# A change to a kernel

A Trainium2 kernel in raw Bass. Each change is traced through the code before it is run; then its result is given, and at the end why.

## The inputs

From the reference program:

~~~python
kernel_name = 'mk_gnn_ffn_d4_gnn_r32_3b1894'
~~~

The reference program's inputs, by name, type and shape:

~~~text
x: float32 [256, 768]
src: int32 [8192]
dst: int32 [8192]
edge_type_34: int32 [8192]
L0_gnn_W1: float32 [768, 6144]
L0_gnn_a_src1: float32 [8, 768]
L0_gnn_a_dst1: float32 [8, 768]
L0_gnn_b1: float32 [6144]
L0_gnn_W2: float32 [6144, 768]
L0_gnn_a_src2: float32 [1, 768]
L0_gnn_a_dst2: float32 [1, 768]
L0_gnn_b2: float32 [768]
L0_ffn_fc1_w: float32 [96, 768]
L0_ffn_fc1_b: float32 [96]
L0_ffn_fc2_w: float32 [768, 96]
L0_ffn_fc2_b: float32 [768]
L0_ffn_gate_pair: float32 [6, 2, 768]
L0_ffn_atom_in_w: float32 [5, 96, 768]
L0_ffn_atom_in_b: float32 [5, 96]
L0_ffn_atom_out_w: float32 [5, 768, 96]
L0_ffn_atom_out_b: float32 [5, 768]
L0_ffn_balance_bias: float32 [6, 2]
L1_gnn_W1: float32 [768, 6144]
L1_gnn_a_src1: float32 [8, 768]
L1_gnn_a_dst1: float32 [8, 768]
L1_gnn_b1: float32 [6144]
L1_gnn_W2: float32 [6144, 768]
L1_gnn_a_src2: float32 [1, 768]
L1_gnn_a_dst2: float32 [1, 768]
L1_gnn_b2: float32 [768]
L1_ffn_W1: float32 [512, 768]
L1_ffn_b1: float32 [512]
L1_ffn_W2: float32 [768, 512]
L1_ffn_b2: float32 [768]
L1_ffn_Wo: float32 [768, 768]
L1_ffn_bo: float32 [768]
L1_ffn_gamma: float32 [768]
L1_ffn_beta: float32 [768]
L2_gnn_W: float32 [768, 768]
L2_gnn_b: float32 [768]
L2_ffn_router_w: float32 [768, 8]
L2_ffn_router_b: float32 [8]
L2_ffn_w1: float32 [8, 768, 64]
L2_ffn_w2: float32 [8, 768, 64]
L2_ffn_w3: float32 [8, 64, 768]
L3_gnn_W_rel: float32 [34, 768, 768]
L3_gnn_W_root: float32 [768, 768]
L3_gnn_b_rgcn: float32 [768]
L3_gnn_W_gcn: float32 [768, 768]
L3_gnn_b_gcn: float32 [768]
L3_ffn_Wr: float32 [768, 8]
L3_ffn_br: float32 [8]
L3_ffn_W1: float32 [8, 768, 96]
L3_ffn_b1: float32 [8, 96]
L3_ffn_W2: float32 [8, 96, 768]
L3_ffn_b2: float32 [8, 768]
L3_ffn_ln_g: float32 [768]
L3_ffn_ln_b: float32 [768]
~~~

## The kernel

This version passes the check below. Parts that the changes do not touch are left out, as marked.

~~~python
from contextlib import ExitStack, contextmanager
import numpy as np
import concourse.bass as bass
from concourse import mybir
FP32 = mybir.dt.float32
BF16 = mybir.dt.bfloat16
FP32R = mybir.dt.float32r
INT32 = mybir.dt.int32
UINT32 = mybir.dt.uint32
ALU = mybir.AluOpType
ACT = mybir.ActivationFunctionType
AX = mybir.AxisListType
P = 128
N = 256
M = N // P
D = 768
K = D // P
E = 8192
ET = E // P
G = 4
RING = 3
HEADS = 8
REL = 34
HALF = D // 2
NONE = -1.0e30
LN_EPS = 1e-5
# ... lines 27 to 32 stand in the diff
EXP3, HID3 = 8, 96
class Steps:
    def __init__(self, eng, sem):
        self.eng, self.sem, self.base, self.n = eng, sem, 0, 0
    def __call__(self, ins):
        ins.then_inc(self.sem, 1)
        self.n += 1
        self.eng.wait_ge(self.sem, self.base + self.n)
    @contextmanager
    def loop(self, first, last, each):
        before = self.n
        with self.eng.Fori(first, last) as i:
            self.base, self.n = (i - first) * each + before, 0
            yield i
            assert self.n == each, self.n
        self.base, self.n = 0, before + (last - first) * each
def gnn_ffn_kernel(nc, t):
    ctx = ExitStack()
    with ctx:
        def sb(name, shape, dt=FP32):
            return ctx.enter_context(nc.sbuf_tensor(name, shape, dt))
        def sem(name):
            return ctx.enter_context(nc.semaphore(name))
        w_in = sb("w_in", [P, 2, 3, D])
# ... lines 57 to 59 left out
        xT_hi = sb("xT_hi", [P, K, N], FP32R)
        xT_lo = sb("xT_lo", [P, K, N], FP32R)
# ... lines 62 to 64 left out
        hid_lo = sb("hid_lo", [P, K, N], FP32R)
        z_b = sb("z_b", [P, K, N])
        h_sb = z_b[:, :, :].rearrange("p (m a) n -> p m (a n)", m=M)
# ... lines 68 to 76 stand in the diff
        hbias_bc = sb("hbias_bc", [P, D])
        b1c = sb("b1c", [P, 2, HEADS * K])
        sbias = sb("sbias", [P, 16])
        ident = sb("ident", [P, P])
        ones = sb("ones", [P, P])
        tril = sb("tril", [P, P])
        zero = sb("zero", [P, 512], BF16)
        zrow = sb("zrow", [P, N])
        iota = sb("iota", [P, N], BF16)
# ... lines 86 to 88 left out
        edge_f = sb("edge_f", [P, 3, ET])
        key = sb("key", [P, ET])
# ... lines 91 to 101 left out
        cnt = sb("cnt", [P, 2, M, N])
# ... lines 103 to 109 left out
        ct = scores_b
        prob = sb("prob", [P, M, N])
        alpha = sb("alpha", [P, M, N])
        aT_hi = sb("aT_hi", [P, M, N], FP32R)
        aT_lo = sb("aT_lo", [P, M, N], FP32R)
        small = sb("small", [P, 8])
# ... lines 116 to 127 left out
        rw_hi = sb("rw_hi", [P, K * 8], FP32R)
        rw_lo = sb("rw_lo", [P, K * 8], FP32R)
        rb = sb("rb", [P, 8])
# ... lines 131 to 140 stand in the diff
        cells = table.rearrange("r (n o) -> (r n) o", o=1)
        key_rows = nc.dram_tensor("key_rows", (ET // G, G * P), FP32, kind="Internal").ap()
        w_full = [sem("w_full_0"), sem("w_full_1")]
        w_row = [sem("w_row_0"), sem("w_row_1")]
        w_high = [sem("w_high_0"), sem("w_high_1")]
        w_low = [sem("w_low_0"), sem("w_low_1")]
        w_used = sem("w_used")
        ld_x, ld_edge, ld_const = sem("ld_x"), sem("ld_edge"), sem("ld_const")
        ld_a, ld_bias = sem("ld_a"), sem("ld_bias")
        ld_mid, ld_gate = sem("ld_mid"), sem("ld_gate")
        ld_ct = [sem("ld_ct0"), sem("ld_ct1")]
        zeroed, cleared = sem("zeroed"), sem("cleared")
        dve_step, pool_step, act_step = sem("dve_step"), sem("pool_step"), sem("act_step")
        consts = sem("consts")
        e_hot, e_used, e_cnt, e_mask = sem("e_hot"), sem("e_used"), sem("e_cnt"), sem("e_mask")
        b_same, b_first = sem("b_same"), sem("b_first")
        key_made, key_turned, key_kept, key_put, ld_key = [sem(s) for s in ("key_made", "key_turned", "key_kept", "key_put", "ld_key")]
        b_taken, b_turn, e_added = sem("b_taken"), sem("b_turn"), sem("e_added")
        e_cntT, e_deg, e_std, e_dinv = sem("e_cntT"), sem("e_deg"), sem("e_std"), sem("e_dinv")
        e_cntT_high, e_cntT_low = sem("e_cntT_high"), sem("e_cntT_low")
        seeded = sem("seeded")
        ln_var, ln_std, ln_xn, ln_t, ln_high, ln_low = [sem("ln_" + s) for s in ("var", "std", "xn", "t", "high", "low")]
        h_mm, h_kept, h_high, h_low = sem("h_mm"), sem("h_kept"), sem("h_high"), sem("h_low")
        scored, src_row, masked, exped, normed = [sem(s) for s in ("scored", "src_row", "masked", "exped", "normed")]
        aT_mm, aT_high, aT_low = sem("aT_mm"), sem("aT_high"), sem("aT_low")
        hid_high, hid_low = sem("hid_high"), sem("hid_low")
        att_mm, z_kept, z_neg, z_exp, elu = sem("att_mm"), sem("z_kept"), sem("z_neg"), sem("z_exp"), sem("elu")
        sum_mm, att2_mm, out_ready = sem("sum_mm"), sem("att2_mm"), sem("out_ready")
        f_mm = [sem(f"ffn{s}_mm") for s in range(4)]
        f_act = [sem(f"ffn{s}_act") for s in range(4)]
        f_dve = [sem(f"ffn{s}_dve") for s in range(4)]
# ... lines 172 to 181 stand in the diff
        SHAPES = {C_FFN0: (P, (3, 3), (ATOMS + 1) * FH), C_FFN0 + 1: (FH + 1, (3, 3), D), C_FFN1: (P, (3, 3), INNER),
                  C_FFN1 + 1: (P, (3, 1), D), C_FFN2: (P, (3, 3), INNER), C_FFN2 + 1: (P, (3, 3), INNER),
                  C_FFN2 + 2: (P, (3, 1), D), C_FFN3 + 1: (HID3 + 1, (3, 3), D), C_FFN3 + 2: (HID3 + 1, (1, 1), D)}
# ... lines 185 to 191 stand in the diff
        def flat(ap):
            return ap.rearrange("p a b -> p (a b)")
        NODE_BANKS = [[(3, 0, 512, 0), (5, 0, 256, 512)], [(6, 0, 512, 0), (7, 0, 256, 512)]]
        SUM_BANKS = [[(0, 0, 512, 0), (2, 0, 256, 512)], [(1, 0, 512, 0), (2, 256, 512, 512)]]
        TURNED = [(1, 2, 3), (2, 5, 4), (0, 1, 2), (2, 5, 4), (0, 1, 2), (0, 1, 2), (3, 4, 5), (4, 6, 7), (0, 1, 2)]
        SUMMED = [(0, SUM_BANKS[0][1]), (1, SUM_BANKS[1][1]), (0, SUM_BANKS[0][0]), (1, SUM_BANKS[1][0])]
# ... lines 198 to 204 stand in the diff
        def _(sp):
            sp.dma_start(x_sb[:, :, :], row_tiles(t["x"], P)).then_inc(ld_x, 16)
            for j, name in enumerate(("src", "dst", "edge_type_34")):
                sp.dma_start(edge_i[:, j, :], t[name]).then_inc(ld_edge, 16)
            def load(n, dram, shape=WHOLE):
                rows_, tiles, cols = shape
                even = rows_ - rows_ % 16
                for p in range(2):
                    part = row_tiles(dram, rows_)[:, p * tiles[0]:p * tiles[0] + tiles[p], :]
                    sp.wait_ge(w_high[p], n)
                    sp.wait_ge(w_low[p], n)
                    sp.dma_start(w_in[0:even, p, 0:tiles[p], 0:cols], part[0:even]).then_inc(w_full[p], 16)
                    if even < rows_:
                        sp.dma_start(w_in[even:rows_, p, 0:tiles[p], 0:cols], part[even:rows_]).then_inc(w_row[p], 16)
            def load_chunk(c, dram):
                load(nth(c), dram, SHAPES.get(c, WHOLE))
            def load_key(b):
                sp.wait_ge(b_same, b)
                sp.dma_start(flat(key_row[:, :, :]), key_rows[bass.ds(b, 1), :].rearrange("a n -> (a n)").partition_broadcast(P)).then_inc(ld_key, 16)
# ... lines 224 to 259 left out
        def _(pool):
            step = Steps(pool, pool_step)
            pool.memset(zrow[:, :], 0.0).then_inc(zeroed, 1)
            pool.memset(ones[:, :], 1.0).then_inc(consts, 1)
            pool.memset(zero[:, :], 0.0).then_inc(consts, 1)
            pool.memset(hat[:, :], 1.0).then_inc(w_used, 2)
            pool.memset(first[:, :], 0.0).then_inc(b_taken, 1)
            for p in range(2):
                pool.memset(small[:, p:p + 1], 0.0).then_inc(w_high[p], 1)
                pool.memset(small[:, 2 + p:3 + p], 0.0).then_inc(w_low[p], 1)
            step(pool.memset(ident[:, :], 0.0))
            step(pool.memset(tril[:, :], DUPLICATE + 1.0))
            pool.affine_select(out=ident[:, :], in_=ident[:, :], compare_op=ALU.not_equal, fill=1.0, base=0,
                               pattern=[[-1, P]], channel_multiplier=1).then_inc(consts, 1)
            pool.affine_select(out=tril[:, :], in_=tril[:, :], compare_op=ALU.is_gt, fill=1.0, base=0,
                               pattern=[[-1, P]], channel_multiplier=1).then_inc(consts, 1)
            pool.iota(iota[:, :], pattern=[[1, N]], base=0, channel_multiplier=0,
# ... lines 277 to 282 stand in the diff
                pool.wait_ge(e_added, b * (16 * G) + 16)
                pool.wait_ge(b_first, b + 1)
                pool.tensor_tensor(value[:, :], first[:, :], ones[:, 0:G], ALU.mult)
                step(pool.tensor_tensor(row_f[:, :], spill[:, bass.ds(b * G, G)], again[:, :], ALU.mult))
# ... lines 287 to 290 left out
            def add(b, g):
                pool.wait_ge(e_added, b * (16 * G) + (16 * g + 16))
                pool.sem_inc(b_turn, 1)
                pool.indirect_dma_start(
                    out=cells, out_offset=bass.IndirectOffsetOnAxis(ap=row_i[:, g:g + 1], axis=0),
                    in_=value[:, g:g + 1], in_offset=None, compute_op=ALU.add).then_inc(e_added, 16)
# ... lines 297 to 300 left out
            pool.wait_ge(consts, NCONST)
            step(pool.tensor_copy(dump_i[:, :], pcol[:, :]))
            pool.wait_ge(cleared, 16)
            pool.indirect_dma_start(
                out=cells, out_offset=bass.IndirectOffsetOnAxis(ap=dump_i[:, :], axis=0),
# ... lines 306 to 311 stand in the diff
                return pe.matmul(out, lhsT, rhs, start=start, stop=stop, **kw)
            def mm3(outs, lhsT, start, stop, **kw):
                for a in range(2):
                    for out, rhs in outs:
                        for b in range(2 - a):
                            last = mm(out, lhsT[a], rhs[b], start and a + b == 0, stop and a == 1, **kw)
                return last
            def part(hi, lo, *idx):
                return hi[idx], lo[idx]
            def weights(n):
                for p in range(2):
                    pe.wait_ge(w_low[p], n + 1)
            def chunk(c):
                weights(nth(c))
            def seed(banks):
                for b in banks:
                    last = mm(bank[b][:, :], zero[:, 0:P], zero[:, :], True, False, skip_group_check=True)
                return last
            def transposed(i):
                for m in range(M):
                    pe.wait_ge(ln_xn, 2 * i + m + 1)
                    for j in range(3):
                        for k in (2 * j, 2 * j + 1):
                            last = pe.transpose(bank[TURNED[i][j]][:, (k % 2) * N + m * P:(k % 2) * N + (m + 1) * P],
                                                xn[:, m, k * P:(k + 1) * P], ident[:, :])
                        if m == M - 1:
                            last.then_inc(ln_t, 1)
            def pair(mark, before, k):
                if k % 2 == 0:
                    pe.wait_ge(mark, before + k // 2 + 1)
            def nodes(m, banks, lhs, rhs, mark=None, before=0):
                n = len(lhs)
                for k in range(n):
                    if mark is not None:
                        pair(mark, before, k)
                    last = mm3([(bank[b][:, c0:c1], rhs(k, o, o + c1 - c0)) for (b, c0, c1, o) in banks[m]],
                               lhs[k], k == 0, k == n - 1)
                return last
            def add(m, lhs, rhs, end=False, mark=None, before=0):
                n = len(lhs)
                for k in range(n):
                    if mark is not None:
                        pair(mark, before, k)
                    last = mm3([(bank[b][:, c0:c1], rhs(k, o, o + c1 - c0)) for (b, c0, c1, o) in SUM_BANKS[m]],
                               lhs[k], False, end and k == n - 1, skip_group_check=True)
                return last
            def node_tile(hi, lo, m, ks):
                return [(hi[:, k, m * P:(m + 1) * P], lo[:, k, m * P:(m + 1) * P]) for k in range(ks)]
            def of_w(half, rows_=P):
                return lambda k, c0, c1: (w_hi[0:rows_, half, k, c0:c1], w_lo[0:rows_, half, k, c0:c1])
            def of_h(sm, c0, c1):
                return h_hi[:, sm, c0:c1], h_lo[:, sm, c0:c1]
# ... lines 364 to 377 left out
            def gat(layer, between=lambda: None):
                c0, n0, b0 = C_GAT[layer], NTH_GAT[layer], layer * HEADS
# ... lines 380 to 394 left out
                def down(h, n, i0, i1):
                    for i in range(i0, i1):
# ... lines 397 to 401 left out
                        last = mm3([(bank[b][:, c0_:c1], of_w(1)(k, o, o + c1 - c0_)) for (b, c0_, c1, o) in SUM_BANKS[m]],
                                   part(hid_hi, hid_lo, slice(0, P), k, slice(m * P, (m + 1) * P)), False,
                                   False, skip_group_check=True)
# ... lines 405 to 448 left out
                for m in range(M):
                    nodes(m, NODE_BANKS, [part(aT_hi, aT_lo, slice(0, P), sm, slice(m * P, (m + 1) * P)) for sm in range(M)],
                          of_h).then_inc(att2_mm, 1)
            pe.wait_ge(consts, NCONST)
            seed((0,)).then_inc(e_used, RING)
            transposed(0)
# ... lines 455 to 465 stand in the diff
                    for a in range(RING):
# ... lines 467 to 473 stand in the diff
            for k in range(K):
                pair(ln_low, 3, k)
                last = mm3([(bank[3][0:NCLS, 0:ATOMS * FH], of_w(0)(k, FH, (ATOMS + 1) * FH))],
                           part(xT_hi, xT_lo, slice(0, P), k, slice(0, NCLS)), k == 0, k == K - 1)
            last.then_inc(f_mm[0], 1)
            for k in range(K):
                last = mm3([(bank[4][0:FH, 0:N], part(xT_hi, xT_lo, slice(0, P), k))], of_w(0)(k, 0, FH), k == 0, k == K - 1)
            last.then_inc(w_used, 1)
# ... lines 482 to 490 left out
            mm(bank[5][0:FH + 1, 0:2 * NCLS], ones[0:NCLS, 0:FH + 1], flat(wdiag[:, :, :])).then_inc(f_mm[0], 1)
# ... lines 492 to 494 left out
            nodes(0, NODE_BANKS, [hid0[0]] + [(ZT[0][:, d * P:(d + 1) * P], ZT[1][:, d * P:(d + 1) * P]) for d in range(ATOMS)],
                  of_w(1, FH + 1)).then_inc(f_mm[0], 1)
            pe.wait_ge(e_cntT_low, 1)
            nodes(1, NODE_BANKS, [hid0[1]], of_w(1, FH + 1)).then_inc(w_used, 1)
# ... lines 499 to 517 left out
            def gcn(s, half, c):
                chunk(c)
                nodes(0, NODE_BANKS, node_tile(xT_hi, xT_lo, 0, K), of_w(half), ln_low, 12 + 9 * s).then_inc(g_mm, 1)
                nodes(1, NODE_BANKS, node_tile(xT_hi, xT_lo, 1, K), of_w(half)).then_inc(w_used, 1)
                pe.wait_ge(e_cntT_low, 1)
                pe.wait_ge(g_low, 2 * s + 2)
                for m in range(M):
                    nodes(m, NODE_BANKS, [part(cntT_hi, cntT_lo, slice(0, P), sm, slice(m * P, (m + 1) * P)) for sm in range(M)],
                          of_h).then_inc(g_out, 1)
            def router(s):
# ... lines 528 to 534 left out
                last.then_inc(f_mm[s], 1)
# ... lines 536 to 539 left out
            for half, banks in ((0, (3, 4)), (1, (5, 7))):
                chunk(C_FFN2 + half)
                for m, b in enumerate(banks):
                    for k in range(K):
# ... lines 544 to 549 stand in the diff
                    for m in range(M):
                        last = pe.transpose(bank[3 + j][:, (k % 2) * N + m * P:(k % 2) * N + (m + 1) * P],
                                            flat(neg_b[:, 2 * m:2 * m + 2, :])[:, k * P:(k + 1) * P], ident[:, :])
                last.then_inc(f_mm[2], 1)
            chunk(C_FFN2 + 2)
# ... lines 555 to 603 stand in the diff
                    for m in range(M):
                        last = pe.transpose(bank[3 + j][0:HID3 + 1, (e % 2) * N + m * P:(e % 2) * N + (m + 1) * P],
                                            ge[:, m, e, :], ident[:, :])
                last.then_inc(f_mm[3], 1)
            pe.wait_ge(f_dve[3], 7)
            chunk(C_FFN3 + 1)
# ... lines 610 to 616 stand in the diff
            act.dma_start(bias_bc[:, :], t["L0_gnn_b2"].partition_broadcast(P)).then_inc(ld_bias, 16)
            act.dma_start(b1c[:, 0, :], t["L0_gnn_b1"]).then_inc(ld_const, 16)
            act.dma_start(b1c[:, 1, :], t["L1_gnn_b1"]).then_inc(ld_const, 16)
# ... lines 620 to 623 left out
            def row_bc(out, dram, mark):
                act.dma_start(out, dram.partition_broadcast(P)).then_inc(mark, 16)
            def load_heads(layer, h):
                for j, a in enumerate(("a_src1", "a_dst1")):
                    row_bc(a_bc[:, j, :], t[f"L{layer}_gnn_{a}"][bass.ds(h, 1), :].rearrange("a n -> (a n)"), ld_a)
            def load_last(layer):
                for j, a in enumerate(("a_src2", "a_dst2")):
                    row_bc(a_bc[:, j, :], t[f"L{layer}_gnn_{a}"][0, :], ld_a)
# ... lines 632 to 648 stand in the diff
                    deviations[0] += 1
                    act.wait_ge(ln_var, deviations[0])
                    keep(std[:, m:m + 1], mv[:, m, 1:2], ln_std, ACT.Sqrt, bias=LN_EPS)
            def transposed(i):
                for j in range(3):
                    act.wait_ge(ln_t, 3 * i + j + 1)
                    keep(flat(xT_hi[:, 2 * j:2 * j + 2, :]), bank[TURNED[i][j]][:, :], ln_high)
# ... lines 656 to 662 left out
            def gat(layer, after):
                c0, n0, b0 = C_GAT[layer], NTH_GAT[layer], layer * HEADS
                def head(h, ahead, first_head=False, last_head=False):
                    u = h + 9 * layer
                    for m, banks in ((0, (5, 6)), (1, (3, 4))):
                        if m == 0:
                            act.wait_ge(h_mm, h + (HEADS * layer + 1))
                        else:
                            act.wait_ge(w_used, h * 2 + used(c0))
# ... lines 672 to 770 left out
            def gcn(s, c):
                act.wait_ge(e_dinv, 1)
                for m in range(M):
                    act.wait_ge(*((g_mm, s + 1) if m == 0 else (w_used, used(c))))
                    for out, mark in ((h_sb, g_kept), (h_hi, g_high)):
                        for (b, c0, c1, o) in NODE_BANKS[m]:
                            keep(out[:, m, o:o + c1 - c0], bank[b][:, c0:c1], mark, scale=dinv[:, m:m + 1])
# ... lines 778 to 790 left out
            act.wait_ge(w_used, used(C_FFN2))
# ... lines 792 to 794 left out
            for j in range(2):
                act.wait_ge(f_mm[2], 2 + j)
                keep(flat(hid_hi[:, 2 * j:2 * j + 2, :]), bank[3 + j][:, :], f_act[2])
            high_chunk(C_ROOT)
            for m in range(M):
                act.wait_ge(*((f_mm[2], 4) if m == 0 else (w_used, used(C_FFN2 + 2))))
# ... lines 801 to 804 left out
            keep(h_hi[:, :, :], xn[:, :, :], x_high)
            act.wait_ge(e_added, 16 * ET + 16)
            def load_counts(r, half):
                act.dma_start(ct[:, half, :, :], table[bass.ds(r * N, N), :].rearrange("(m p) n -> p m n", p=P))\
# ... lines 809 to 823 stand in the diff
            row_bc(rb[:, :], t["L3_ffn_br"], ld_mid)
            row_bc(hbias_bc[:, :], t["L3_ffn_b1"], ld_mid)
            row_bc(gamma_bc[:, :], t["L3_ffn_ln_g"], ld_mid)
# ... lines 827 to 839 left out
            for j in range(4):
                act.wait_ge(f_mm[3], 3 + j)
# ... lines 842 to 844 left out
        def _(dve):
            step = Steps(dve, dve_step)
            add_, mul, mx = ALU.add, ALU.mult, ALU.max
            def tt(out, a, b, op):
                return dve.tensor_tensor(out, a, b, op)
            def ts(out, a, s1, op0, s2=None, op1=None):
                return dve.tensor_scalar(out, a, s1, s2, op0, op1) if op1 is not None else dve.tensor_scalar(out, a, s1, None, op0)
            def dot(out, a, b, acc, op0=mul, op1=add_):
                return dve.tensor_tensor_reduce(out=out, in0=a, in1=b, scale=1.0, scalar=0.0, op0=op0, op1=op1, accum_out=acc)
            def low_of(out, whole, high_, mark):
                tt(out, whole, high_.bitcast(FP32), ALU.subtract).then_inc(mark, 1)
            def low(n, half, shape=WHOLE, parts=(0, 1)):
                rows_, tiles, cols = shape
                for p in parts:
                    dve.wait_ge(w_high[p], n + 1)
                    low_of(w_lo[0:rows_, half, 3 * p:3 * p + tiles[p], 0:cols], w_in[0:rows_, p, 0:tiles[p], 0:cols],
                           w_hi[0:rows_, half, 3 * p:3 * p + tiles[p], 0:cols], w_low[p])
            def low_chunk(c, parts=(0, 1)):
                low(nth(c), c % 2, SHAPES.get(c, WHOLE), parts)
# ... lines 864 to 887 left out
            def transposed(i):
                for j in range(3):
                    dve.wait_ge(ln_high, 3 * i + j + 1)
                    low_of(flat(xT_lo[:, 2 * j:2 * j + 2, :]), bank[TURNED[i][j]][:, :], flat(xT_hi[:, 2 * j:2 * j + 2, :]), ln_low)
# ... lines 892 to 944 left out
            def gat(layer):
                c0, n0 = C_GAT[layer], NTH_GAT[layer]
# ... lines 947 to 987 left out
            dve.wait_ge(consts, NCONST)
            dve.wait_ge(ld_x, 16)
            for m in range(M):
                normalise(m)
            turned(0, bias=0)
# ... lines 993 to 1006 stand in the diff
                for a in range(RING):
                    one_hot(i * RING + a, a)
# ... lines 1009 to 1016 stand in the diff
            last.then_inc(e_mask, 1)
            dve.wait_ge(e_mask, 1)
# ... lines 1019 to 1022 left out
            dve.wait_ge(ln_xn, 2 * 1 + 1)
# ... lines 1024 to 1026 left out
            dve.tensor_reduce(deg[:, :], cnt[:, 0, :, :], AX.X, add_).then_inc(e_deg, 1)
# ... lines 1028 to 1072 left out
            def ffn0_out(m):
                dve.wait_ge(*((f_mm[0], 3) if m == 0 else (w_used, used(C_FFN0 + 1))))
# ... lines 1075 to 1082 left out
            def affine_out(m, bias):
# ... lines 1084 to 1091 left out
                return dve.scalar_tensor_tensor(x_sb[:, m, :], h_sb[:, m, :], rstd[:, m:m + 1], x_sb[:, m, :], mul, add_)
            turned(3)
            low_chunk(C_FFN1 + 1, parts=(1,))
            for j in range(2):
# ... lines 1096 to 1101 stand in the diff
            low_chunk(C_GCN2)
            dve.wait_ge(ld_mid, LD_MID[1])
            plus_beta()
            for m in range(M):
                dve.wait_ge(*((f_mm[1], 4) if m == 0 else (w_used, used(C_FFN1 + 2))))
# ... lines 1107 to 1115 left out
            def gcn_out(s):
                def stream(m):
                    dve.wait_ge(g_out, 2 * s + m + 1)
                    for (b, c0, c1, o) in NODE_BANKS[m]:
                        xs = x_sb[:, m, o:o + c1 - c0]
# ... lines 1121 to 1137 left out
            def route(s):
                dve.wait_ge(f_mm[s], 1)
# ... lines 1140 to 1142 left out
                tt(lg[:, 1, :, :], lg[:, 0, :, :], bc(lg[:, 15, :, 0:1]), ALU.subtract).then_inc(f_dve[s], 1)
# ... lines 1144 to 1153 left out
            dve.wait_ge(w_used, used(C_FFN2 + 1))
# ... lines 1155 to 1157 left out
            for m in range(M):
                hm = flat(neg_b[:, 2 * m:2 * m + 2, :]).rearrange("p (e h) -> p e h", e=EXP2)
                last = tt(hm, hm, lg[:, 7, m, :].unsqueeze(2).to_broadcast([P, EXP2, HID2]), mul)
            last.then_inc(f_dve[2], 1)
            for j in range(2):
# ... lines 1163 to 1168 stand in the diff
                normalise(m)
# ... lines 1170 to 1200 stand in the diff
            low_chunk(C_FFN3 + 1)
            gcn_out(1)
            turned(8)
# ... lines 1204 to 1214 left out
            for m in range(M):
                dve.wait_ge(*((f_mm[3], 2) if m == 0 else (w_used, used(C_FFN3))))
# ... lines 1217 to 1276 left out
~~~

## The check

Each version is built for the chip and then run in the instruction-level simulator with its race detector on. The run must end, and the outputs must be finite and agree with the reference within bounds. A version can fail by a data race, a semaphore race, a deadlock, NaN or inf, wrong values, a read of memory that it has not written, or a refusal by the build. The simulator fills memory that was never written with NaN and refuses most reads of bytes that still belong to an earlier tile.

## Change 1, to the kernel above

~~~diff
--- before.py
+++ after.py
@@ -27,6 +27,7 @@
 DUMP = REL * N * N
 ROWS = REL * N + 2 * N
 DUPLICATE = 256.0
+EXACT = 4096.0
 NCLS, ATOMS, FH = 6, 5, 96
 INNER = 512
 EXP2, HID2 = 8, 64
@@ -68,9 +69,9 @@
         neg_b = sb("neg_b", [P, K, N])
         xn = neg_b[:, :, :].rearrange("p (m a) n -> p m (a n)", m=M)
         b1_head = sb("b1_head", [P, K])
-        spare = sb("spare", [P, 1552])
+        spare = sb("spare", [P, RING * G * (N + REL) // 2])
         junk = spare[:, 0:D]
-        ge = spare[:, :].rearrange("p (m e h) -> p m e h", m=M, e=EXP3)
+        ge = spare[:, 0:M * EXP3 * (HID3 + 1)].rearrange("p (m e h) -> p m e h", m=M, e=EXP3)
         a_bc = sb("a_bc", [P, 2, D])
         gamma_bc, beta_bc = a_bc[:, 0, :], a_bc[:, 1, :]
         bias_bc = sb("bias_bc", [P, D])
@@ -131,10 +132,20 @@
         lg = sb("lg", [P, 16, M, 8])
         outb = spare[:, 0:D].bitcast(BF16).rearrange("p (m n) -> p m n", m=M)
         deg = sb("deg", [P, M])
+        rdeg = sb("rdeg", [P, M, REL])
+        rinv = sb("rinv", [P, M, REL])
+        rsel = sb("rsel", [P, M, REL])
+        rtmp = sb("rtmp", [P, M, REL])
+        many = sb("many", [P, 4])
+        rstar = sb("rstar", [P, 2])
+        xinv = sb("xinv", [P, M])
+        widx = sb("widx", [P, K])
+        xrow_f = sb("xrow_f", [P, K + M])
+        xrow_i = sb("xrow_i", [P, K + M], UINT32)
         sd = sb("sd", [P, M])
-        def batches(buf):
-            return buf[:, 0:RING * G * N // 2].bitcast(BF16).rearrange("p (a g n) -> p a g n", a=RING, g=G)
-        all_src, all_dst = batches(spare), batches(a_bc[:, :, :].rearrange("p a n -> p (a n)"))
+        def batches(buf, n):
+            return buf[:, 0:RING * G * n // 2].bitcast(BF16).rearrange("p (a g n) -> p a g n", a=RING, g=G)
+        all_src, all_dst = batches(spare, N + REL), batches(a_bc[:, :, :].rearrange("p a n -> p (a n)"), N)
         hrow = prob[0:FH + 1, 0, :]
         bank = [ctx.enter_context(nc.psum_tensor(f"bank{i}", [P, 512], FP32)) for i in range(8)]
         table = nc.dram_tensor("table", (ROWS, N), FP32, kind="Internal").ap()
@@ -172,10 +183,12 @@
         atoms_kept, atoms_t = sem("atoms_kept"), sem("atoms_t")
         g_mm, g_kept, g_high, g_low, g_out = [sem("gcn_" + s) for s in ("mm", "kept", "high", "low", "out")]
         rw_high, rw_low = sem("rw_high"), sem("rw_low")
-        r_norm, r_t, r_thigh, r_tlow, r_mm, r_high, r_low = [sem("rel_" + s) for s in ("norm", "t", "thigh", "tlow", "mm", "high", "low")]
+        r_count, r_mm, r_high, r_low, r_out, r_acc = [sem("rel_" + s) for s in ("count", "mm", "high", "low", "out", "acc")]
+        x_many, x_type, x_rows, x_ready = [sem(s) for s in ("x_many", "x_type", "x_rows", "x_ready")]
+        w_gathered, ld_excess = sem("w_gathered"), sem("ld_excess")
         x_high, x_low = sem("x_high"), sem("x_low")
         stored = sem("stored")
-        C_GAT, C_FFN0, C_FFN1, C_GCN2, C_FFN2, C_ROOT, C_REL, C_GCN3, C_FFN3 = (0, 20), 18, 38, 41, 42, 45, 46, 80, 81
+        C_GAT, C_FFN0, C_FFN1, C_GCN2, C_FFN2, C_ROOT, C_REL, C_GCN3, C_FFN3 = (0, 20), 18, 38, 41, 42, 45, 46, 81, 82
         def nth(c):
             return c - 1 if c < C_GAT[1] else c - 3
         NTH_GAT = (0, 18)
@@ -185,7 +198,7 @@
         WHOLE = (P, (3, 3), D)
         def used(c):
             return c + 3
-        NCONST = 7
+        NCONST = 8
         LD_MID = {1: 16 * 3, 2: 16 * 6, 3: 16 * 11}
         def row_tiles(dram, n):
             return dram.rearrange("(k p) n -> p k n", p=n)
@@ -198,7 +211,8 @@
         HT3 = [[flat(ap[0:HID3 + 1, 2 * j:2 * j + 2, :]) for ap in (hid_hi, hid_lo)] for j in range(3)] + \
               [[ap[0:HID3 + 1, 0, 0:512] for ap in (h_hi, h_lo)]]
         ZT = [flat(ap[0:FH + 1, 2:6, :])[:, 0:ATOMS * P] for ap in (hid_hi, hid_lo)]
-        REL_A = [alpha, prob]
+        REL_C = [aT_hi, aT_lo]
+        REL_BANKS = [[(0, 0, 512, 0), (2, 0, 256, 512)], [(1, 0, 512, 0), (6, 0, 256, 512)]]
         REL_T = [(hid_hi, hid_lo), (xT_hi, xT_lo)]
         block = ctx.enter_context(nc.Block())
         @block.sync
@@ -277,6 +291,8 @@
                       allow_small_or_imprecise_dtypes=True).then_inc(consts, 1)
             pool.iota(pcol[:, :], pattern=[[0, 1]], base=DUMP, channel_multiplier=1,
                       allow_small_or_imprecise_dtypes=True).then_inc(consts, 1)
+            pool.iota(widx[:, :], pattern=[[P, K]], base=0, channel_multiplier=1,
+                      allow_small_or_imprecise_dtypes=True).then_inc(consts, 1)
             pool.iota(iota8[:, :], pattern=[[1, 8]], base=-8, channel_multiplier=0,
                       allow_small_or_imprecise_dtypes=True).then_inc(consts, 1)
             def index(b):
@@ -306,6 +322,24 @@
                 in_=zrow[:, 0:1], in_offset=None, compute_op=ALU.add).then_inc(e_added, 16)
             with step.loop(0, ET // G, 3) as b:
                 batch(b)
+            pool.wait_ge(x_rows, 1)
+            pool.tensor_copy(xrow_i[:, :], xrow_f[:, :]).then_inc(x_ready, 1)
+            pool.wait_ge(x_ready, 1)
+            n = nth(C_REL + REL)
+            for p in range(2):
+                pool.wait_ge(w_high[p], n)
+                pool.wait_ge(w_low[p], n)
+                for k in range(3):
+                    pool.indirect_dma_start(
+                        out=w_in[:, p, k, :], out_offset=None, in_=t["L3_gnn_W_rel"],
+                        in_offset=bass.IndirectOffsetOnAxis(ap=xrow_i[:, 3 * p + k:3 * p + k + 1], axis=0)).then_inc(w_gathered, 16)
+                if p == 0:
+                    pool.wait_ge(e_added, 16 * ET + 16)
+                    pool.wait_ge(r_count, REL - 1)
+                    for m in range(M):
+                        pool.indirect_dma_start(
+                            out=ct[:, 0, m, :], out_offset=None, in_=table,
+                            in_offset=bass.IndirectOffsetOnAxis(ap=xrow_i[:, K + m:K + m + 1], axis=0)).then_inc(ld_excess, 16)
         @block.tensor
         def _(pe):
             def mm(out, lhsT, rhs, start=True, stop=True, **kw):
@@ -455,11 +489,12 @@
             def count():
                 pe.wait_ge(key_made, 1)
                 pe.transpose(bank[7][0:ET, 0:P], key[:, :], ident[:, :]).then_inc(key_turned, 1)
+                seed((1,))
                 def count_batch(b, a):
                     pe.wait_ge(e_hot, b + 1)
                     for g in range(G):
                         for m in range(M):
-                            last = mm(bank[0][:, m * N:(m + 1) * N], all_dst[:, a, g, m * P:(m + 1) * P], all_src[:, a, g, :],
+                            last = mm(bank[m][:, 0:N + REL], all_dst[:, a, g, m * P:(m + 1) * P], all_src[:, a, g, :],
                                       False, False, skip_group_check=True)
                     last.then_inc(e_used, 1)
                 with pe.Fori(0, ET // G // RING) as i:
@@ -467,7 +502,9 @@
                         count_batch(i * RING + a, a)
                 for a in range(ET // G % RING):
                     count_batch(ET // G // RING * RING + a, a)
-                mm(bank[0][:, :], zero[:, 0:P], zero[:, :], False, True, skip_group_check=True).then_inc(e_cnt, 1)
+                for m in range(M):
+                    last = mm(bank[m][:, :], zero[:, 0:P], zero[:, :], False, True, skip_group_check=True)
+                last.then_inc(e_cnt, 1)
             gat(0, count)
             transposed(1)
             chunk(C_FFN0)
@@ -544,6 +581,8 @@
                         last = mm3([(bank[b][:, :], of_w(half)(k, 0, INNER))], part(xT_hi, xT_lo, slice(0, P), k, slice(m * P, (m + 1) * P)),
                                    k == 0, k == K - 1)
                 last.then_inc(w_used, 1)
+            pe.wait_ge(x_many, 1)
+            mm(bank[1][:, 0:2], ones[:, :], many[:, 0:2]).then_inc(x_type, 1)
             pe.wait_ge(f_dve[2], 2)
             for j in range(2):
                 for k in (2 * j, 2 * j + 1):
@@ -555,49 +594,62 @@
             nodes(0, NODE_BANKS, node_tile(hid_hi, hid_lo, 0, INNER // P), of_w(0), f_dve[2], 2).then_inc(f_mm[2], 1)
             nodes(1, NODE_BANKS, node_tile(hid_hi, hid_lo, 1, INNER // P), of_w(0)).then_inc(w_used, 1)
             transposed(6)
-            seed((0, 1, 2))
+            def product(m, lhs, half, mark=None, before=0):
+                for k in range(K):
+                    if mark is not None:
+                        pair(mark, before, k)
+                    last = mm3([(bank[b][:, c0:c1], of_w(half)(k, o, o + c1 - c0)) for (b, c0, c1, o) in REL_BANKS[m]],
+                               lhs[k], k == 0, k == K - 1)
+                return last
             chunk(C_ROOT)
-            add(0, node_tile(xT_hi, xT_lo, 0, K), of_w(1), mark=ln_low, before=18)
-            add(1, node_tile(xT_hi, xT_lo, 1, K), of_w(1)).then_inc(w_used, 1)
-            def turn_rel(r, half):
-                pe.wait_ge(r_norm, r + 1)
-                for sm in range(M):
-                    for m in range(M):
-                        last = pe.transpose(bank[7][:, sm * N + m * P:sm * N + (m + 1) * P], REL_A[half][:, m, sm * P:(sm + 1) * P], ident[:, :])
-                last.then_inc(r_t, 1)
-            def mean(r):
-                pe.wait_ge(r_tlow, r + 1)
+            pe.wait_ge(x_rows, 1)
+            product(0, node_tile(xT_hi, xT_lo, 0, K), 1, ln_low, 18).then_inc(r_out, 1)
+            product(1, node_tile(xT_hi, xT_lo, 1, K), 1).then_inc(w_used, 1)
+            def mean(r, half):
+                pe.wait_ge(r_count, r + 1)
                 for j in range(3):
                     for k in (2 * j, 2 * j + 1):
                         for sm in range(M):
-                            last = mm3([(bank[3 + j][:, (k % 2) * N:(k % 2 + 1) * N], part(aT_hi, aT_lo, slice(0, P), sm))],
-                                       of_h(sm, k * P, (k + 1) * P), sm == 0, sm == M - 1)
+                            for b, h in enumerate(of_h(sm, k * P, (k + 1) * P)):
+                                last = mm(bank[3 + j][:, (k % 2) * N:(k % 2 + 1) * N], h, REL_C[half][:, sm, :],
+                                          sm + b == 0, sm + b == 2)
                     last.then_inc(r_mm, 1)
-            def relation(r, half, ahead=True, end=False):
-                if ahead:
-                    turn_rel(r + 1, 1 - half)
+            def excess():
+                pe.wait_ge(r_count, REL + 1)
+                for j in range(3):
+                    for k in (2 * j, 2 * j + 1):
+                        for sm in range(M):
+                            for b, h in enumerate(of_h(sm, k * P, (k + 1) * P)):
+                                last = mm(bank[3 + j][:, (k % 2) * P:(k % 2 + 1) * P], h, REL_C[0][:, sm, 0:P],
+                                          sm + b == 0, sm + b == 2)
+                    last.then_inc(r_mm, 1)
+            def relation(r, half, following):
                 pe.wait_ge(r_low, r * 3 + 3)
                 weights(r + nth(C_REL))
-                add(0, node_tile(*REL_T[half], 0, K), of_w(half), end)
-                if ahead:
-                    mean(r + 1)
-                add(1, node_tile(*REL_T[half], 1, K), of_w(half), end).then_inc(w_used, 1)
-            turn_rel(0, 0)
+                pe.wait_ge(r_acc, r * 2 + 1)
+                product(0, node_tile(*REL_T[half], 0, K), half).then_inc(r_out, 1)
+                following()
+                pe.wait_ge(r_acc, r * 2 + 2)
+                product(1, node_tile(*REL_T[half], 1, K), half).then_inc(w_used, 1)
             pe.wait_ge(x_low, 1)
-            mean(0)
+            mean(0, 0)
             with pe.Fori(0, REL // 2 - 1) as i:
-                relation(i * 2, 0)
-                relation(i * 2 + 1, 1)
-            relation(REL - 2, 0)
-            relation(REL - 1, 1, False, True)
+                relation(i * 2, 0, lambda: mean(i * 2 + 1, 1))
+                relation(i * 2 + 1, 1, lambda: mean(i * 2 + 2, 0))
+            relation(REL - 2, 0, lambda: mean(REL - 1, 1))
+            relation(REL - 1, 1, excess)
+            pe.wait_ge(r_low, REL * 3 + 3)
+            weights(REL + nth(C_REL))
+            pe.wait_ge(r_acc, REL * 2 + 1)
+            product(0, node_tile(*REL_T[0], 0, K), 0).then_inc(w_used, 1)
             transposed(7)
-            gcn(1, 0, C_GCN3)
+            gcn(1, 1, C_GCN3)
             transposed(8)
             router(3)
             chunk(C_FFN3)
-            nodes(0, NODE_BANKS, node_tile(xT_hi, xT_lo, 0, K), of_w(1)).then_inc(f_mm[3], 1)
+            nodes(0, NODE_BANKS, node_tile(xT_hi, xT_lo, 0, K), of_w(0)).then_inc(f_mm[3], 1)
             pe.wait_ge(f_dve[3], 1)
-            nodes(1, NODE_BANKS, node_tile(xT_hi, xT_lo, 1, K), of_w(1)).then_inc(w_used, 1)
+            nodes(1, NODE_BANKS, node_tile(xT_hi, xT_lo, 1, K), of_w(0)).then_inc(w_used, 1)
             pe.wait_ge(f_dve[3], 3)
             for j in range(4):
                 for e in (2 * j, 2 * j + 1):
@@ -610,7 +662,7 @@
             chunk(C_FFN3 + 2)
             for m in range(M):
                 last = nodes(m, NODE_BANKS, [[ap[:, (e % 2) * N + m * P:(e % 2) * N + (m + 1) * P] for ap in HT3[e // 2]] for e in range(EXP3)],
-                             lambda e, a, b: of_w(e // K, HID3 + 1)(e if e < K else (e - K) * 3, a, b))
+                             lambda e, a, b: of_w(1 - e // K, HID3 + 1)(e if e < K else (e - K) * 3, a, b))
                 last.then_inc(w_used, 1)
         @block.scalar
         def _(act):
@@ -632,17 +684,17 @@
             def keep(out, ps, mark, func=ACT.Copy, **kw):
                 act.activation(out, ps, func, **kw).then_inc(mark, 1)
             odd_rows = [0, 0]
-            def high(n, free, half, shape=WHOLE, parts=(0, 1)):
+            def high(n, free, half, shape=WHOLE, parts=(0, 1), loaded=None):
                 rows_, tiles, cols = shape
                 act.wait_ge(w_used, free)
                 for p in parts:
-                    act.wait_ge(w_full[p], n * 16)
+                    act.wait_ge(w_full[p], (n if loaded is None else loaded) * 16)
                     if rows_ % 16:
                         odd_rows[p] += 16
                         act.wait_ge(w_row[p], odd_rows[p])
                     keep(w_hi[0:rows_, half, 3 * p:3 * p + tiles[p], 0:cols], w_in[0:rows_, p, 0:tiles[p], 0:cols], w_high[p])
             def high_chunk(c):
-                high(nth(c), used(c - 2), c % 2, SHAPES.get(c, WHOLE))
+                high(nth(c), used(c - 2), c % 2, SHAPES.get(c, WHOLE), loaded=nth(c) - (1 if c > C_REL + REL else 0))
             deviations = [0]
             def deviation(*tiles):
                 for m in tiles:
@@ -809,15 +861,26 @@
                    .then_inc(ld_ct[half], 16)
             load_counts(0, 0)
             load_counts(1, 1)
-            with act.Fori(0, REL // 2) as i:
+            def round_means(r, half, more):
+                if more:
+                    act.wait_ge(r_count, r + 1)
+                    load_counts(r + 2, half)
+                high(r + nth(C_REL), r + used(C_REL - 2), half)
+                for j in range(3):
+                    act.wait_ge(r_mm, r * 3 + (j + 1))
+                    keep(flat(REL_T[half][0][:, 2 * j:2 * j + 2, :]), bank[3 + j][:, :], r_high)
+            with act.Fori(0, REL // 2 - 1) as i:
                 for half in range(2):
-                    act.wait_ge(r_t, i * 2 + (half + 1))
-                    keep(flat(aT_hi[:, :, :]), bank[7][:, :], r_thigh)
-                    load_counts(i * 2 + (half + 2), half)
-                    high(i * 2 + (nth(C_REL) + half), i * 2 + (used(C_REL - 2) + half), half)
-                    for j in range(3):
-                        act.wait_ge(r_mm, i * 6 + (3 * half + j + 1))
-                        keep(flat(REL_T[half][0][:, 2 * j:2 * j + 2, :]), bank[3 + j][:, :], r_high)
+                    round_means(i * 2 + half, half, True)
+            for r in (REL - 2, REL - 1):
+                round_means(r, r % 2, False)
+            for p in range(2):
+                act.wait_ge(w_gathered, 48 * p + 48)
+                high(REL + nth(C_REL), REL + used(C_REL - 2), 0, parts=(p,), loaded=REL + nth(C_REL) - 1)
+            for j in range(3):
+                act.wait_ge(r_mm, REL * 3 + (j + 1))
+                keep(REL_T[0][0][:, 2 * j:2 * j + 2, 0:P], bank[3 + j][:, 0:N].rearrange("p (k n) -> p k n", k=2), r_high)
+            high_chunk(C_GCN3)
             high_chunk(C_GCN3)
             transposed(7)
             act.dma_start(rw[:, :].rearrange("p (k e) -> p k e", k=K), row_tiles(t["L3_ffn_Wr"], P)).then_inc(ld_mid, 16)
@@ -993,14 +1056,16 @@
             low(1, 0)
             dve.wait_ge(ld_edge, 48)
             step(dve.tensor_copy(edge_f[:, :, :], edge_i[:, :, :]))
-            step(dve.scalar_tensor_tensor(key[:, :], edge_f[:, 2, :], float(N), edge_f[:, 1, :], mul, add_))
-            dve.scalar_tensor_tensor(key[:, :], key[:, :], float(N), edge_f[:, 0, :], mul, add_).then_inc(key_made, 1)
+            step(dve.scalar_tensor_tensor(key[:, :], edge_f[:, 2, :], float(N), edge_f[:, 0, :], mul, add_))
+            dve.scalar_tensor_tensor(key[:, :], key[:, :], float(N), edge_f[:, 1, :], mul, add_).then_inc(key_made, 1)
             dve.wait_ge(key_made, 1)
             step(ts(spill[:, :], key[:, :], -1.0, mul, pcol[:, 0:1], add_))
             def one_hot(b, a):
                 dve.wait_ge(e_used, b + 1)
+                tt(all_src[:, a, :, N:N + REL], iota[:, 0:REL].unsqueeze(1).to_broadcast([P, G, REL]),
+                   edge_f[:, 2, bass.ds(b * G, G)].unsqueeze(2).to_broadcast([P, G, REL]), ALU.is_equal)
                 for g in range(G):
-                    for j, out in ((0, all_src), (1, all_dst)):
+                    for j, out in ((0, all_src[:, :, :, 0:N]), (1, all_dst)):
                         last = dve.tensor_scalar(out[:, a, g, :], iota[:, :], edge_f[:, j, bass.ds(b * G + g, 1)], None, ALU.is_equal)
                 last.then_inc(e_hot, 1)
             with dve.Fori(0, ET // G // RING) as i:
@@ -1009,8 +1074,10 @@
             for a in range(ET // G % RING):
                 one_hot(ET // G // RING * RING + a, a)
             dve.wait_ge(e_cnt, 1)
-            for j in range(2):
-                last = dve.tensor_copy(flat(cnt[:, j, :, :]), bank[0][:, :])
+            for m in range(M):
+                for j in range(2):
+                    dve.tensor_copy(cnt[:, j, m, :], bank[m][:, 0:N])
+                last = dve.tensor_copy(rdeg[:, m, :], bank[m][:, N:N + REL])
             step(last)
             for m in range(M):
                 last = tt(cnt[:, 0, m, m * P:(m + 1) * P], cnt[:, 0, m, m * P:(m + 1) * P], ident[:, :], add_)
@@ -1096,6 +1163,18 @@
                 dve.wait_ge(f_act[1], 4 * j + 4)
                 low_of(hid_lo[:, 2 * j:2 * j + 2, :], z_b[:, 2 * j:2 * j + 2, :], hid_hi[:, 2 * j:2 * j + 2, :], f_dve[1])
             low_chunk(C_FFN1 + 2)
+            step(ts(flat(rsel[:, :, :]), flat(rdeg[:, :, :]), EXACT, ALU.is_gt))
+            step(ts(flat(rinv[:, :, :]), flat(rdeg[:, :, :]), 1.0, mx))
+            step(dve.reciprocal(flat(rinv[:, :, :]), flat(rinv[:, :, :])))
+            for m in range(M):
+                last = dot(rtmp[:, m, :], rsel[:, m, :], rinv[:, m, :], xinv[:, m:m + 1])
+            step(last)
+            for m in range(M):
+                last = dot(rtmp[:, m, :], rsel[:, m, :], iota[:, 0:REL], many[:, 2 + m:3 + m])
+            step(last)
+            step(tt(many[:, 2:3], many[:, 2:3], many[:, 3:4], add_))
+            ts(many[:, 0:1], many[:, 2:3], float(D), mul)
+            ts(many[:, 1:2], many[:, 2:3], float(N), mul).then_inc(x_many, 1)
             for j in range(3):
                 dve.wait_ge(f_act[1], 8 + 4 * j + 4)
                 low_of(xT_lo[:, 2 * j:2 * j + 2, :], neg_b[:, 2 * j:2 * j + 2, :], xT_hi[:, 2 * j:2 * j + 2, :], f_dve[1])
@@ -1163,6 +1242,10 @@
                 dve.wait_ge(f_act[2], 4 + j)
                 low_of(flat(hid_lo[:, 2 * j:2 * j + 2, :]), bank[3 + j][:, :], flat(hid_hi[:, 2 * j:2 * j + 2, :]), f_dve[2])
             low_chunk(C_ROOT)
+            dve.wait_ge(x_type, 1)
+            step(dve.tensor_copy(rstar[:, :], bank[1][:, 0:2]))
+            tt(xrow_f[:, 0:K], widx[:, :], rstar[:, 0:1].to_broadcast([P, K]), add_)
+            tt(xrow_f[:, K:K + M], widx[:, 0:M], rstar[:, 1:2].to_broadcast([P, M]), add_).then_inc(x_rows, 1)
             for m in range(M):
                 dve.wait_ge(f_act[2], 7 + 2 * m)
                 step(dve.scalar_tensor_tensor(x_sb[:, m, :], outb[:, m, :], lg[:, 4, m, 0:1], x_sb[:, m, :], mul, add_))
@@ -1170,31 +1253,69 @@
             turned(6, bias=3)
             dve.wait_ge(x_high, 1)
             low_of(h_lo[:, :, :], xn[:, :, :], h_hi[:, :, :], x_low)
-            def shares(half, landed):
+            def counts(half, landed):
                 dve.wait_ge(ld_ct[half], landed)
-                step(dve.tensor_reduce(small[:, 0:M], ct[:, half, :, :], AX.X, add_))
-                step(ts(small[:, 2:4], small[:, 0:M], 1.0, mx))
-                step(dve.reciprocal(small[:, 4:6], small[:, 2:4]))
-                for m in range(M):
-                    last = ts(REL_A[half][:, m, :], ct[:, half, m, :], small[:, 4 + m:5 + m], mul)
-                last.then_inc(r_norm, 1)
-            shares(0, 16)
-            with step.loop(0, REL // 2, 6) as i:
+                ts(flat(REL_C[half][:, :, :]), flat(ct[:, half, :, :]), EXACT, ALU.min).then_inc(r_count, 1)
+            def excess(landed):
+                dve.wait_ge(ld_excess, landed)
+                step(ts(flat(prob[:, :, :]), flat(ct[:, 0, :, :]), -EXACT, add_, 0.0, mx))
+                tt(REL_C[0][:, :, 0:P], prob[:, :, 0:P], prob[:, :, P:N], add_).then_inc(r_count, 1)
+            def summed(u, m):
+                dve.wait_ge(*((r_out, u + 1) if m == 0 else (w_used, u + used(C_ROOT))))
+            def root(m):
+                summed(0, m)
+                for (b, c0, c1, o) in REL_BANKS[m]:
+                    last = tt(xn[:, m, o:o + c1 - c0], bank[b][:, c0:c1], hbias_bc[:, o:o + c1 - c0], add_)
+                last.then_inc(r_acc, 1)
+            def weighted(m, banks, weight):
+                for (b, c0, c1, o) in banks:
+                    xs = xn[:, m, o:o + c1 - c0]
+                    last = dve.scalar_tensor_tensor(xs, bank[b][:, c0:c1], weight, xs, mul, add_)
+                return last
+            def accumulate(r, m):
+                summed(r + 1, m)
+                weighted(m, REL_BANKS[m], rinv[:, m, bass.ds(r, 1)]).then_inc(r_acc, 1)
+            def mean_low(r, half):
+                for j in range(3):
+                    dve.wait_ge(r_high, r * 3 + (j + 1))
+                    low_of(flat(REL_T[half][1][:, 2 * j:2 * j + 2, :]), bank[3 + j][:, :],
+                           flat(REL_T[half][0][:, 2 * j:2 * j + 2, :]), r_low)
+            counts(0, 16)
+            low(nth(C_REL), 0)
+            mean_low(0, 0)
+            counts(1, 16)
+            for m in range(M):
+                root(m)
+                dve.wait_ge(r_acc, m + 1)
+            low(nth(C_REL) + 1, 1)
+            accumulate(0, 0)
+            mean_low(1, 1)
+            with dve.Fori(1, REL // 2) as i:
                 for half in range(2):
-                    dve.wait_ge(r_thigh, i * 2 + (half + 1))
-                    low_of(flat(aT_lo[:, :, :]), bank[7][:, :], flat(aT_hi[:, :, :]), r_tlow)
-                    low(i * 2 + (nth(C_REL) + half), half)
-                    shares(1 - half, i * 16 + (16 + 16 * half))
-                    for j in range(3):
-                        dve.wait_ge(r_high, i * 6 + (3 * half + j + 1))
-                        low_of(flat(REL_T[half][1][:, 2 * j:2 * j + 2, :]), bank[3 + j][:, :],
-                               flat(REL_T[half][0][:, 2 * j:2 * j + 2, :]), r_low)
+                    r = i * 2 + half
+                    counts(half, i * 16 + 16)
+                    dve.wait_ge(r_acc, r * 2 - 1)
+                    accumulate(r - 2, 1)
+                    low(r + nth(C_REL), half)
+                    accumulate(r - 1, 0)
+                    mean_low(r, half)
+            excess(16 * M)
+            dve.wait_ge(r_acc, REL * 2 - 1)
+            accumulate(REL - 2, 1)
+            low(nth(C_REL) + REL, 0)
+            accumulate(REL - 1, 0)
+            for j in range(3):
+                dve.wait_ge(r_high, REL * 3 + (j + 1))
+                low_of(REL_T[0][1][:, 2 * j:2 * j + 2, 0:P], bank[3 + j][:, 0:N].rearrange("p (k n) -> p k n", k=2),
+                       REL_T[0][0][:, 2 * j:2 * j + 2, 0:P], r_low)
+            accumulate(REL - 1, 1)
             low_chunk(C_GCN3)
-            dve.wait_ge(w_used, used(C_REL + REL - 1))
-            for m in range(M):
-                for (b, c0, c1, o) in SUM_BANKS[m]:
-                    last = tt(xn[:, m, o:o + c1 - c0], bank[b][:, c0:c1], hbias_bc[:, o:o + c1 - c0], add_)
-                last.then_inc(ln_xn, 1)
+            dve.wait_ge(r_acc, REL * 2 + 2)
+            dve.wait_ge(w_used, used(C_REL + REL))
+            for m in range(M):
+                weighted(m, REL_BANKS[0], xinv[:, m:m + 1]).then_inc(ln_xn, 1)
+            transposed(7)
+            low_chunk(C_FFN3)
             transposed(7)
             low_chunk(C_FFN3)
             gcn_low(1)
~~~

### Trace

1. Hunks in order.
   - Constants: `EXACT`; `spare` grows to 3·4·290/2 = 1740 floats; `ge` is sliced to 2·8·97 = 1552.
   - New small tiles (`rdeg`, `rinv`, `rsel`, `rtmp`, `many`, `xrow_i` and others); `batches(buf, n)`.
   - Semaphores: `r_count`, `r_out`, `r_acc`, `x_*`, `w_gathered`, `ld_excess`. `C_GCN3` becomes 81, `C_FFN3` 82, `NCONST` 8. `REL_C`, `REL_BANKS` are new.
   - Pool: `widx` iota, gathers into `w_in` and `ct`.
   - PE: counting in banks 0 and 1, `x_type` matmul in bank 1, relation products in banks 0, 1, 2, 6, means in banks 3 to 5, an excess pass; the `of_w` halves are swapped.
   - ACT: `high(..., loaded=)`, `round_means`, excess copies, and one added `high_chunk(C_GCN3)` above the existing one.
   - DVE: new key order, wider one-hot, `rdeg` copies, the `x_many`/`x_rows` chain, the relation loop on `r_acc`, and added `transposed(7)` and `low_chunk(C_FFN3)` above the existing pair.

2. Counting. `mm(bank[m][:, 0:N + REL], ...)` writes 290 fp32 columns, 1160 bytes, inside one bank. Bank 0 is seeded before `transposed(0)`; `seed((1,))` comes in `count()`, after bank 1 served `TURNED[0]`. Is bank 1 still being read there? The place where `gat` calls `between` is left out, so this stays undecided. `all_src` is 3·4·290 bf16 = 1740 floats, exactly `spare`. The one-hot writes columns 0:256 and 256:290, and `last` is the final op of the in-order queue, so `e_hot` follows every write of the batch.

3. Key order. The key becomes (type·256 + src)·256 + dst, so a relation's table slice has src on rows. `mean` uses `h` as lhsT over src rows and `REL_C` as rhs over dst columns, giving features by dst. `rdeg` holds [dst, relation] because lhsT is `all_dst`. The axes agree, and the reciprocal is applied per dst partition in `accumulate`.

4. Const count. One iota is added with `consts` +1, and `NCONST` goes from 7 to 8. This matches.

5. Chunk numbering. `nth(46)` = 43 is relation 0, relation 33 is n = 76, and the excess chunk is `nth(80)` = 77. `w_high[p]` starts at 1 by the Pool memset and gains one per chunk, so it is n + 1 after chunk n. Pool waits `w_high[p] >= 77` and `w_low[p] >= 77`, which chunk 76 brings. The gather increments `w_gathered` and not `w_full`, so chunk 78 (`C_GCN3`) is the 77th load on `w_full`; `loaded=nth(c) - 1` gives 77. This agrees. Three gathers per p give 48 and 96; can p = 1 gathers help meet the wait for 48? Pool issues p = 0 first, and its next wait is on `e_added` and `r_count`, not on the first gathers, so p = 1 increments could mix in. The p = 1 gathers start once `w_high[1]` and `w_low[1]` reach 77. That makes the wait for 48 doubtful, and it is kept as a possible fault.

6. Relation loop. r = 0: `counts(0,16)` gives `r_count` 1, PE `mean(0,0)` gives `r_mm` 1 to 3, ACT copies to `r_high` 1 to 3, and DVE gives `r_low` 1 to 3. `root` waits `r_out` 1, then `w_used`, and makes `r_acc` 1 and 2. `relation(0)` waits `r_acc` 1 and gives `r_out` 2; `mean(1)` waits `r_count` 2, present. `accumulate(0,0)` gives `r_acc` 3. Middle trip i = 1, r = 2: `counts(0, 32)` needs the ACT load after `r_count` 1; then `r_acc >= 3`, `accumulate(0,1)` gives 4, and `accumulate(1,0)` gives 5. Last: r = 33 leads to `r_acc` 67 after the m = 0 part, and PE's excess product waits `REL*2+1` = 69, made by `accumulate(33,0)`; the count runs 2 + 2·33 + 1 = 69. `accumulate(33,1)` gives 70, which DVE awaits. No cycle appears.

7. `ct` and `REL_C` reuse. `load_counts(r + 2, half)` follows `r_count >= r + 1`, so DVE has read the half. Pool's excess gather waits `r_count >= 33`, after the read of relation 32 in half 0. `excess(32)` writes `aT_hi` after `mean_low(33)`, which follows means 32 and 33. Closed.

8. ACT tail. The text after the excess copies is `high_chunk(C_GCN3)` twice. The hunk header confirms it: 3 leading context lines, 20 added and 3 trailing make the 26 stated, so the duplicate is real code. First call: n = 78, half 1, waits `w_used >= used(79)` = 82 and `w_full[p] >= 77*16`, writes `w_hi[:, 1, ...]`, and brings `w_high[p]` to 79. The second call's waits are already satisfied, so it starts directly, rereads `w_in`, rewrites the same `w_hi` half, and brings `w_high[p]` to 80.

9. What keeps the second copy apart from other engines? DVE's `low_chunk(C_GCN3)` waits `w_high[p] >= 79`, which the first copy meets, then reads `w_hi[:, 1, ...]` as `high_`. ACT has no wait on `w_low` or on DVE before rewriting those bytes, so read and write are unordered. PE's `chunk(C_GCN3)` waits only `w_low[p] >= 79`, and that increment does not depend on the second copy either.

10. `w_in` has the same gap. SP's load of n = 79 waits `w_high[p] >= 79` and `w_low[p] >= 79`, the first copy plus DVE's one pass. Its DMA then overwrites `w_in` while the second ACT copy may still be reading it. No semaphore joins the two.

11. DVE tail. `transposed(7)` and `low_chunk(C_FFN3)` each run twice, over one context pair. `w_high` is one ahead, so the first `low(79)` wait for 80 is met by the duplicate copy of chunk 78, and DVE can read `w_hi` half 0 and `w_in` before chunk 79 is copied. The second `transposed(7)` reads banks 4, 6, 7 again, rewrites `xT_lo` beside PE's `gcn(1, 1, C_GCN3)` reads, and puts `ln_low` three ahead. Every later count is shifted, so wrong values or a stall would follow.

12. Weighing. Build refusals were not found: `ct` and `w_in` are SBUF, and each DVE op on PSUM has one PSUM tensor input. The earliest certain fault is the repeated ACT copy: its write of `w_hi` half 1 is unordered with DVE's read, and its read of `w_in` is unordered with SP's next load. Step 5's shared `w_gathered` is only possible and lies near the same kind of error. The forecast is a data race reported at the tail of the relation section, before wrong numbers or a hang can be seen.

Verdict before the run: it fails with a data race (chance of passing: 4 in 100).

### Result

The version failed with a semaphore race.

~~~text
SemaphoreRace: Activation (I-3851) waits for semaphore $204 w_gathered >= 48, which can be met by Pool (I-413) (incremented it to 16), Pool (I-416) (incremented it to 32), Pool (I-419) (incremented it to 48) and also by Pool (I-432) (incremented it to 64), Pool (I-435) (incremented it to 80), Pool (I-438) (incremented it to 96): on hardware the wait may pass after either.
~~~

## Trying a fix

Step 5 found it: Activation's wait `w_gathered >= 48` can be met by Pool's p = 1 gathers, I-432 to I-438. They must be ordered after the first 48, which a Pool wait supplies without another semaphore. The surplus copies of steps 8 to 11 must go too.

~~~diff
--- before.py
+++ after.py
@@ -335,4 +335,5 @@
                         in_offset=bass.IndirectOffsetOnAxis(ap=xrow_i[:, 3 * p + k:3 * p + k + 1], axis=0)).then_inc(w_gathered, 16)
                 if p == 0:
+                    pool.wait_ge(w_gathered, 48)
                     pool.wait_ge(e_added, 16 * ET + 16)
                     pool.wait_ge(r_count, REL - 1)
@@ -882,5 +883,4 @@
                 keep(REL_T[0][0][:, 2 * j:2 * j + 2, 0:P], bank[3 + j][:, 0:N].rearrange("p (k n) -> p k n", k=2), r_high)
             high_chunk(C_GCN3)
-            high_chunk(C_GCN3)
             transposed(7)
             act.dma_start(rw[:, :].rearrange("p (k e) -> p k e", k=K), row_tiles(t["L3_ffn_Wr"], P)).then_inc(ld_mid, 16)
@@ -1317,6 +1317,4 @@
             transposed(7)
             low_chunk(C_FFN3)
-            transposed(7)
-            low_chunk(C_FFN3)
             gcn_low(1)
             low_chunk(C_FFN3 + 1)
~~~

Pool issues the second three gathers only after its own wait for 48, so their increments follow the ones that Activation counts. The new wait depends only on gathers already issued, so it closes no cycle. With one copy of each tail line, `w_high`, `w_low` and `ln_low` advance once per chunk or turn again. What remains is the left-out code: bank 1 during counting, and the gather's view of `L3_gnn_W_rel`. A pass is likely. Chance of passing: 80 in 100.

The patched version passed the check.

The pass confirms the patched version, though not on a chip. The Pool wait cures the fault and over-orders: it gives up the overlap of the first three gathers with the `ct` gathers and the `p = 1` gathers. "must be ordered" is too strong, since a semaphore per `p` would do. `ln_low` moves by three per turn, not "once". No run tested the Pool wait alone, or the removal of the surplus lines alone.

## Why change 1 failed

The Trainium skill's DMA page states the rule: each engine of a DMA posts its own +1, so where DMAs in flight share a semaphore, a wait for the first's count can pass on the second's increments. That page reports stale reads on trn2 from this pattern, so a chip could be harmed: ACT could copy `w_in[:, 0]` before the gathered rows land. Before the change these lines held no gathers.

The trace in hindsight. Step 5 found the real fault, noting that `p = 1` increments "could mix in", but left it "doubtful", and step 12 ranked it below the repeated copy. No printed wait orders the two groups, and `act.wait_ge(w_gathered, 48 * p + 48)` also stands above both `high_chunk(C_GCN3)` calls, which should have put it first.

Step 8's conclusion stands but its count is wrong: the hunk has 19 added lines and 7 context lines, `for half in range(2):` being context in the middle, not 20 and 6. The repeated ACT copy of steps 8 to 10 and the repeated DVE pair of step 11 were real code, and the patched version has each only once. Step 11's "or a stall" does not follow: surplus increments only let waits for at least a count pass earlier, and the waits of the repeated pair are already met. Whether the checker would have reported either as a data race is not run.

To carry over. When a change adds groups of DMAs that count on one semaphore, check that the second group's increments are ordered after the first group's, or after the wait that counts only the first; if neither holds, that wait can be met by the second group. A semaphore for each group also removes the fault. Place such a wait in its engine's order before ranking it below later faults.
